# A change to a kernel

A Trainium2 kernel in raw Bass. Each change is traced through the code before it is run; then its result is given, and at the end why.

## The inputs

From the reference program:

~~~python
kernel_name = 'mk_flamingo_gated_d1_seqx_r8_9b2ece'
~~~

The reference program's inputs, by name, type and shape:

~~~text
x: float32 [2, 512, 128]
ctx_1024: float32 [2, 77, 128]
g_xattn: float32 [1]
g_ffn: float32 [1]
L0_xattn_Wq: float32 [128, 128]
L0_xattn_bq: float32 [128]
L0_xattn_Wk: float32 [128, 128]
L0_xattn_bk: float32 [128]
L0_xattn_Wv: float32 [128, 128]
L0_xattn_bv: float32 [128]
L0_ffn_w12: float32 [8, 512, 128]
L0_ffn_w3: float32 [8, 128, 256]
L0_ffn_gate_w: float32 [8, 128]
~~~

## The kernel

This version passes the check below. Parts that the changes do not touch are left out, as marked.

~~~python
import concourse.bass as bass
from concourse import mybir
from contextlib import ExitStack
F32 = mybir.dt.float32
F32R = mybir.dt.float32r
U32 = mybir.dt.uint32
ALU = mybir.AluOpType
ACT = mybir.ActivationFunctionType
AX = mybir.AxisListType
P = 128
B = 2
T = 4
TOK = P * T
D = 128
J = 77
E = 8
HALVES = 2 * E
WCOL = 3 * P
EPS = 1e-5
SCALE = float(D) ** -0.5
# ... lines 21 to 27 stand in the diff
RING = 8
SHORT = 4
DOWN_LAG = 8
SPLIT = 4
LOW_BY_VECTOR = STEPS - 1
# ... lines 33 to 47 stand in the diff
    x_rows = x.rearrange("b (p i) d -> b p i d", i=T)
    out_rows = out.rearrange("b (p i) d -> b p i d", i=T)
    with ExitStack() as ctx:
        def sb(name, shape, dt=F32):
            return ctx.enter_context(nc.sbuf_tensor(name, shape, dt))
        def bank(name):
            return ctx.enter_context(nc.psum_tensor(name, [P, 512], F32))
        def sem(name):
            return ctx.enter_context(nc.semaphore(name))
        par_a = sb("par_a", [P, COLS_A])
        par_q = sb("par_q", [P, D])
        par_b = sb("par_b", [P, COLS_B])
        w_raw = sb("w_raw", [P, HALVES, WCOL])
# ... lines 61 to 67 stand in the diff
        table_load = sb("table_load", [P, T])
        number = sb("number", [P, T, 2, E])
        sel = sb("sel", [2 * E, E])
        pick = sb("pick", [P, E, P], F32R)
        gates = sb("gates", [P, 2])
        half_gate = sb("half_gate", [P, 2])
        gate_pair = sb("gate_pair", [P, 2, E], F32R)
        wq_sum = sb("wq_sum", [P, 1])
        wq_centred = sb("wq_centred", [P, D])
# ... lines 77 to 83 stand in the diff
        rstd = sb("rstd", [P, 2 * B, T])
        x_col = sb("x_col", [P, B, TOK])
        sim = sb("sim", [P, B, T, J])
# ... lines 87 to 93 stand in the diff
        x2 = sb("x2", [P, B, T, D])
        x2_n = sb("x2_n", [P, B, T, D])
# ... lines 96 to 109 stand in the diff
        spread_1 = sb("spread_1", [P, E, TOK])
        silu = sb("silu", [P, SHORT, TOK])
# ... lines 112 to 115 left out
        y_col = x_col
        y_rest = x_col[:, 0]
        y_out = x2_n
        H1 = [bank("H1a"), bank("H1b")]
        H2 = [bank("H2a"), bank("H2b")]
        PB = [bank("PBa"), bank("PBb")]
        Y = [bank("Ya"), bank("Yb")]
        H1.append(PB[0])
        H2.append(PB[1])
# ... lines 125 to 136 stand in the diff
            return tiles(banks[b][i], n)[:, i]
        s_x = [sem("x_landed0"), sem("x_landed1")]
        s_par_a, s_par_q, s_par_b = sem("params_a_landed"), sem("params_q_landed"), sem("params_b_landed")
        s_w = [sem(f"weights_landed{q}") for q in range(len(PIECES))]
        s_out = sem("out_written")
        s_scratch, s_spread = sem("probs_in_scratch"), [sem(f"probs_spread{q}") for q in range(E // 2)]
# ... lines 143 to 149 stand in the diff
        s_sim, s_top, s_exp = sem("sim_psum"), sem("top_ready"), sem("exp_ready")
        s_et, s_ec, s_o = sem("exp_transposed_psum"), sem("exp_columns_ready"), sem("attended_psum")
# ... lines 152 to 157 stand in the diff
        s_silu, s_glu, s_hid = sem("silu_ready"), sem("glu_ready"), sem("hidden_ready")
        s_hhi, s_hlo, s_hlo_v = sem("hidden_hi_ready"), sem("hidden_lo_ready"), sem("hidden_lo_ready_vector")
        s_y = sem("y_added")
        s_whi, s_wlo = sem("w_hi_ready"), sem("w_lo_ready")
        s_yc, s_yt, s_fin = sem("y_columns_ready"), sem("y_transposed_psum"), sem("result_ready")
        block = ctx.enter_context(nc.Block())
        @block.sync
        def _(sp):
            sp.dma_start(x_in[:, 0], x_rows[0]).then_inc(s_x[0], 16)
            sp.dma_start(par_q[:], params_q).then_inc(s_par_q, 16)
            sp.dma_start(par_b[:], params_b).then_inc(s_par_b, 16)
            sp.dma_start(x_in[:, 1], x_rows[1]).then_inc(s_x[1], 16)
# ... lines 170 to 177 left out
            for q in range(E // 2):
                sp.dma_start(spread_1[:, 2 * q:2 * q + 2],
                             scratch[2 * q:2 * q + 2].unsqueeze(0).broadcast_to([P, 2, TOK])).then_inc(s_spread[q], 16)
            sp.wait_ge(s_fin, 1)
            sp.dma_start(out_rows[0], y_out[:, 0]).then_inc(s_out, 16)
            for half, rows in enumerate(HALF_TILES):
                sp.wait_ge(s_fin, 2 + 2 * half)
                sp.dma_start(out_rows[1][:, rows], y_out[:, 1, rows]).then_inc(s_out, 16)
# ... lines 186 to 199 stand in the diff
                               op=ALU.add).then_inc(s_const, 1)
            pool.wait_ge(s_const, 7)
            pool.tensor_copy(pick[0:2 * E], sel[:].unsqueeze(2).broadcast_to([2 * E, E, P])).then_inc(s_const, 1)
            def power(k, batch, which_tiles):
                pool.wait_ge(s_var, k + 1)
                pool.tensor_tensor(out=rstd[:, batch, which_tiles], in0=var_eps[:, batch, which_tiles],
                                   in1=minus_half[:, which_tiles], op=ALU.pow).then_inc(s_rstd, 1)
            def w_low(h):
                pool.wait_ge(s_whi, h + 1)
                pool.tensor_tensor(out=w_lo[:, h], in0=w_raw[:, h], in1=w_hi[:, h], op=ALU.subtract).then_inc(s_wlo, 1)
            def low_part(s):
# ... lines 211 to 213 left out
                pool.tensor_tensor(out=hid_lo[:, s % RING], in0=hid[:, s % SHORT], in1=hid_hi[:, s % RING],
                                   op=ALU.subtract).then_inc(s_hlo, 1)
            gate_w = par_b[:, C_GATE:C_GATE + E]
            pool.wait_ge(s_par_b, 16)
            pool.tensor_copy(gate_pair[:, 0], gate_w).then_inc(s_gp, 1)
# ... lines 219 to 231 stand in the diff
                w_low(h)
            power(4, 3, slice(0, T))
# ... lines 234 to 239 left out
            for s in range(6, STEPS):
# ... lines 241 to 243 left out
        def _(act):
            act.dma_start(par_a[:], params_a).then_inc(s_par_a, 16)
            act.wait_ge(s_const, 2)
            act.activation(table_load[:], minus_half[:], ACT.Exp)
            def w_high(h):
                if h == 0 or PIECE_OF[h] != PIECE_OF[h - 1]:
                    act.wait_ge(s_w[PIECE_OF[h]], 16)
                act.activation(w_hi[:, h], w_raw[:, h], ACT.Copy).then_inc(s_whi, 1)
            def x_columns(b):
                act.wait_ge(s_xt, b + 1)
                act.activation(x_col[:, b], ps_x[b][:], ACT.Copy).then_inc(s_xc, 1)
            def exps(b, i, tops):
                act.wait_ge(s_top, tops)
                act.activation(e_row[:, b, i], sim[:, b, i], ACT.Exp, bias=top[:, b, i:i + 1],
                               accum_out=e_sum[:, b, i:i + 1]).then_inc(s_exp, 1)
            def exp_columns(b, k, first, n):
                cols = slice(first * P, (first + n) * P)
                act.wait_ge(s_et, k + 1)
                act.activation(e_col[:, b, cols], ps_e[b][first][0:J, cols], ACT.Copy).then_inc(s_ec, 1)
            def x2_high(b, k, cols):
                act.wait_ge(s_x2t, k + 1)
# ... lines 265 to 271 stand in the diff
                    act.activation(prob_col[:], ps_prob[b][:], ACT.Copy).then_inc(s_pc, 1)
                else:
                    act.activation(prob_row[:], ps_prob[b][0:E], ACT.Copy).then_inc(s_pc, 1)
            def bring(g):
                e = g - E
                act.wait_ge(s_spread[e // 2], 16)
                act.wait_ge(s_hid, 2 * g - 2)
                act.activation(PB[g % 2][:], spread_1[:, e], ACT.Copy).then_inc(s_pb1, 1)
            act.wait_ge(s_kps, 1)
            act.activation(k_col[:], ps_k[:, 0:B * J], ACT.Identity, bias=par_a[:, C_BK:C_BK + 1]).then_inc(s_k, 1)
            act.wait_ge(s_aps, 1)
            act.activation(a_col[:], ps_a[:, 0:B * J], ACT.Copy, scale=SCALE).then_inc(s_a, 1)
            x_columns(0)
            act.wait_ge(s_cps, 1)
# ... lines 286 to 301 stand in the diff
            exps(1, 0, T + 1)
            exps(1, 1, T + 1)
            w_high(5)
            x2_high(0, 1, HALF_COLS[1])
# ... lines 306 to 311 stand in the diff
                    act.wait_ge(s_glu, s - SHORT + 1)
                act.activation(silu[:, s % SHORT], H1[bank_of(s)][:], ACT.Silu).then_inc(s_silu, 1)
            def hidden_high(s):
# ... lines 315 to 317 left out
                act.activation(hid_hi[:, s % RING], hid[:, s % SHORT], ACT.Copy).then_inc(s_hhi, 1)
            for s in range(STEPS):
                silu_step(s)
                for g in range(E, HALVES):
# ... lines 322 to 334 stand in the diff
                    for i in range(2 * (s - 8), 2 * (s - 8) + 2):
                        act.activation(x2_n[:, 1, i], x2[:, 1, i], ACT.Identity, bias=shift_n[:, i:i + 1],
                                       scale=rstd[:, 3, i:i + 1]).then_inc(s_xn, 1)
                if s == 11:
                    x2_high(1, 2, slice(0, TOK))
                if s == 14:
                    gap(1)
                if s == 17:
                    prob_columns(1)
# ... lines 344 to 350 stand in the diff
            act.wait_ge(s_yt, 1)
            act.wait_ge(s_y, STEPS - SPLIT + 2)
            act.activation(y_rest[:, HALF_COLS[1]], ps_rest[:, HALF_COLS[1]], ACT.Copy).then_inc(s_yc, 1)
        @block.vector
        def _(dve):
            links = [0]
            def note(instruction):
                links[0] += 1
                instruction.then_inc(s_chain, 1)
            def all_noted():
                dve.wait_ge(s_chain, links[0])
            def chain(instruction):
                note(instruction)
                all_noted()
            dve.memset(zeros_r[:].bitcast(F32), 0.0).then_inc(s_zeros, 1)
            dve.memset(prob_pair[:].rearrange("p i m -> p (i m)").bitcast(F32), 0.0).then_inc(s_zeros, 1)
            def part_stats(k, i, rows):
                note(dve.bn_stats(stats[:, k, i], rows))
            def variances(k, which_tiles):
                all_noted()
                for i in range(which_tiles.start, which_tiles.stop):
                    note(dve.bn_aggr(moments[:, k, i], stats[:, k, i]))
                all_noted()
                dve.tensor_tensor(var_eps[:, k, which_tiles], moments[:, k, which_tiles, 1], eps[:, which_tiles],
                                  ALU.add).then_inc(s_var, 1)
            def sim_tile(b, i):
                note(dve.scalar_tensor_tensor(out=sim[:, b, i], in0=tile_of(ps_sim, b, i, J),
                                              scalar=rstd[:, b, i:i + 1], in1=c_all[:, b], op0=ALU.mult, op1=ALU.add))
            def top_tiles(b, which_tiles, link):
# ... lines 380 to 395 stand in the diff
                                             op1=ALU.mult).then_inc(s_xn, 1)
            def x2_low(b, k, cols):
                dve.wait_ge(s_xhi, k + 1)
# ... lines 399 to 434 stand in the diff
                if s >= RING:
                    dve.wait_ge(s_hid, s - RING + 1)
                dve.tensor_tensor(glu[:, s % RING], silu[:, s % SHORT], H2[bank_of(s)][:], ALU.mult).then_inc(s_glu, 1)
            def hidden_step(s):
                dve.wait_ge(s_glu, s + 1)
                if s < HALVES:
                    dve.wait_ge(s_pb, s // 2 + 1)
                else:
                    dve.wait_ge(s_pb1, s // 2 + 1 - E)
                if s >= SHORT:
                    dve.wait_ge(s_hlo, s - SHORT + 1)
                dve.tensor_tensor(hid[:, s % SHORT], glu[:, s % RING], PB[s // 2 % 2][:], ALU.mult).then_inc(s_hid, 1)
            all_tiles = slice(0, T)
            dve.wait_ge(s_par_q, 16)
            chain(dve.reduce_sum(wq_sum[:], par_q[:], AX.X))
            dve.scalar_tensor_tensor(out=wq_centred[:], in0=wq_sum[:].broadcast_to([P, D]), scalar=-1.0 / D, in1=par_q[:],
                                     op0=ALU.mult, op1=ALU.add).then_inc(s_wq, 1)
            dve.wait_ge(s_x[0], 16)
            for i in range(T):
                part_stats(0, i, x_in[:, 0, i])
            dve.wait_ge(s_const, 4)
            variances(0, all_tiles)
# ... lines 457 to 462 stand in the diff
            sim_tile(0, 0)
            dve.wait_ge(s_sim, 2)
            sim_tile(0, 1)
            top_tiles(0, slice(0, 1), links[0] - 1)
            dve.wait_ge(s_sim, 3)
            sim_tile(0, 2)
            top_tiles(0, slice(1, 2), links[0] - 1)
            dve.wait_ge(s_sim, 4)
# ... lines 471 to 483 stand in the diff
            dve.wait_ge(s_o, 2)
            residual_tile(0, 1)
            dve.wait_ge(s_chain, links[0] - 1)
            part_stats(B, 0, x2[:, 0, 0])
# ... lines 488 to 527 stand in the diff
                    residual_tile(1, 1)
                if s == 4:
                    residual_tile(1, 2)
                    residual_tile(1, 3)
                    all_noted()
                    part_stats(B + 1, 0, x2[:, 1, 0])
                    part_stats(B + 1, 1, x2[:, 1, 1])
                if s == 5:
# ... lines 536 to 542 stand in the diff
                    dve.scalar_tensor_tensor(out=shift_n[:], in0=moments[:, B + 1, :, 0], scalar=-1.0, in1=rstd[:, B + 1],
                                             op0=ALU.mult, op1=ALU.mult).then_inc(s_nmr, 1)
                if s == 11:
                    x2_low(1, 2, slice(0, TOK))
                if s == 13:
                    best_two(1)
                if s == 14:
                    places(1)
                if s == 15:
                    probabilities(1)
# ... lines 553 to 560 stand in the diff
            dve.tensor_tensor(hid_lo[:, s % RING], hid[:, s % SHORT], hid_hi[:, s % RING].bitcast(F32),
                              ALU.subtract).then_inc(s_hlo_v, 1)
            dve.wait_ge(s_yt, 2)
            for rows in HALF_TILES:
                dve.tensor_tensor(y_out[:, 1, rows], x2[:, 1, rows], tiles(ps_fin[1])[:, rows], ALU.add).then_inc(s_fin, 1)
            dve.wait_ge(s_yt, 3)
            dve.wait_ge(s_fin, 3)
            dve.tensor_tensor(y_out[:, 1, rows], y_out[:, 1, rows], tiles(ps_fin[2])[:, rows], ALU.add).then_inc(s_fin, 1)
        @block.tensor
        def _(pe):
            def keep_warm(passes, bank_):
                zeros = zeros_r[:].unsqueeze(1).broadcast_to([P, TOK // P, P])
                for _ in range(passes):
                    pe.matmul(tiles(bank_), zeros_r[:], zeros, start=True, stop=True)
# ... lines 575 to 606 stand in the diff
                bank_ = (H1, H2)[part][bank_of(s)]
                weights_ = (w_lo if low else w_hi)[:, h, part * P:(part + 1) * P]
                return pe.matmul(bank_[:, cols], weights_, x_part[:, b, cols], start=start, stop=stop,
                                 skip_group_check=True)
            def up(s):
# ... lines 612 to 616 left out
                if s >= 3:
                    pe.wait_ge(s_glu, s - 2 if s < 5 else s - 1)
                for part, ready in enumerate((s_h1, s_h2)):
                    up_part(s, part, False, x2_hi, start=True)
                    up_part(s, part, False, x2_lo)
                    up_part(s, part, True, x2_hi, stop=True).then_inc(ready, 1)
# ... lines 623 to 628 stand in the diff
            def down(s, cols=slice(0, TOK), rest=False):
                b, h = divmod(s, HALVES)
                bank_ = ps_rest if rest else Y[b]
                first = s == STEPS - SPLIT if rest else h == 0
                w3 = slice(2 * P, 3 * P)
# ... lines 634 to 637 left out
                pe.matmul(bank_[:, cols], w_hi[:, h, w3], hid_hi[:, s % RING, cols], start=first, stop=False,
                          skip_group_check=True)
                pe.matmul(bank_[:, cols], w_hi[:, h, w3], hid_lo[:, s % RING, cols], start=False, stop=False,
                          skip_group_check=True)
                return pe.matmul(bank_[:, cols], w_lo[:, h, w3], hid_hi[:, s % RING, cols], start=False, stop=True,
                                 skip_group_check=True)
# ... lines 644 to 650 stand in the diff
            ctx_col = par_a[:, C_CTX:C_CTX + B * J]
            pe.wait_ge(s_par_a, 16)
            pe.matmul(ps_k[:, 0:B * J], par_a[:, C_WK:C_WK + D], ctx_col, start=True, stop=True).then_inc(s_kps, 1)
            pe.wait_ge(s_const, 3)
            x_transposes(0)
            pe.wait_ge(s_k, 1)
            pe.wait_ge(s_wq, 1)
# ... lines 658 to 672 stand in the diff
                pe.wait_ge(s_exp, i + 1)
                return exp_transpose(0, i)
            exp_transpose_0(0).then_inc(s_et, 1)
            exp_transpose_0(1).then_inc(s_et, 1)
            pe.wait_ge(s_v, 1)
# ... lines 678 to 689 stand in the diff
            last.then_inc(s_sim, 1)
            x2_transpose(0, 0)
            x2_transpose(0, 1).then_inc(s_x2t, 1)
# ... lines 693 to 702 stand in the diff
            x2_transpose(0, 2)
            x2_transpose(0, 3).then_inc(s_x2t, 1)
            pe.wait_ge(s_xlo, 1)
# ... lines 706 to 713 stand in the diff
                up_part(0, part, True, x2_hi, second)
# ... lines 715 to 721 stand in the diff
                up_part(1, part, True, x2_hi, second, stop=True).then_inc(ready, 1)
            for s in range(STEPS):
                if s >= 2:
                    up(s)
                if s == 1:
                    pe.wait_ge(s_exp, 2 * T)
                    for i in range(T):
                        last = exp_transpose(1, i)
                    last.then_inc(s_et, 1)
                if s == 2:
                    pe.wait_ge(s_ec, 4)
# ... lines 733 to 739 stand in the diff
                    if spread_step(g) == s:
# ... lines 741 to 743 left out
                if s == 10:
                    for i in range(T):
                        last = x2_transpose(1, i)
# ... lines 747 to 753 stand in the diff
                    y_transposes(0, y_col[:, 0], slice(0, T))
            for s in range(STEPS - DOWN_LAG, STEPS - SPLIT):
                down(s).then_inc(s_y, 1)
            for s in range(STEPS - SPLIT, STEPS):
                last = down(s, HALF_COLS[0])
            last.then_inc(s_y, 1)
            pe.wait_ge(s_glu, STEPS)
            for s in range(STEPS - SPLIT, STEPS):
                last = down(s, HALF_COLS[1], rest=True)
                if s == STEPS - 2:
                    y_transposes(1, y_col[:, 1], slice(0, T))
            last.then_inc(s_y, 1)
            y_transposes(2, y_rest, HALF_TILES[1])
def kernel(x, ctx_1024, g_xattn, g_ffn, L0_xattn_Wq, L0_xattn_bq, L0_xattn_Wk, L0_xattn_bk, L0_xattn_Wv,
           L0_xattn_bv, L0_ffn_w12, L0_ffn_w3, L0_ffn_gate_w):
    import numpy as np
    import concourse.bacc as bacc
    from concourse.bass_utils import run_bass_kernel_spmd
    keys = [
        L0_xattn_Wk, np.reshape(np.transpose(ctx_1024, (2, 0, 1)), (D, B * J)),
        np.reshape(L0_xattn_bk, (D, 1)), np.reshape(L0_xattn_bq, (D, 1)),
    ]
# ... lines 776 to 782 stand in the diff
    w3 = np.transpose(np.reshape(L0_ffn_w3, (E, D, 2, P)), (3, 0, 2, 1))
    weights = np.concatenate([np.reshape(w12, (P, HALVES, 2 * P)), np.reshape(w3, (P, HALVES, P))], axis=2)
    arrays = {
        "x": np.ascontiguousarray(x),
        "params_a": np.ascontiguousarray(np.concatenate(keys, axis=1)),
        "params_q": np.ascontiguousarray(np.transpose(L0_xattn_Wq)),
        "params_b": np.ascontiguousarray(np.concatenate(others, axis=1)),
        "weights": np.ascontiguousarray(weights),
# ... lines 791 to 794 left out
    out = nc.dram_tensor("out", (B, TOK, D), F32, kind="ExternalOutput").ap()
# ... lines 796 to 799 left out
~~~

## The check

Each version is built for the chip and then run in the instruction-level simulator with its race detector on. The run must end, and the outputs must be finite and agree with the reference within bounds. A version can fail by a data race, a semaphore race, a deadlock, NaN or inf, wrong values, a read of memory that it has not written, or a refusal by the build. The simulator fills memory that was never written with NaN and refuses most reads of bytes that still belong to an earlier tile.

## Change 1, to the kernel above

~~~diff
--- before.py
+++ after.py
@@ -21,7 +21,8 @@
 C_WK, C_CTX, C_BK, C_BQ = 0, D, D + B * J, D + B * J + 1
 COLS_A = C_BQ + 1
 C_WV, C_GATE, C_GX, C_GF, C_BV = 0, D, D + E, D + E + 1, D + E + 2
-COLS_B = C_BV + D
+COLS_B = C_BV + 1
+DX = D + E
 PIECES = (2, 2, 4, 4, 4)
 PIECE_OF = [q for q, n in enumerate(PIECES) for _ in range(n)]
 STEPS = B * HALVES
@@ -33,15 +34,17 @@
 HALF_COLS = [slice(0, TOK // 2), slice(TOK // 2, TOK)]
 HALF_TILES = [slice(0, T // 2), slice(T // 2, T)]
 def hid_done(s):
-    if s < 5:
+    if s < 4:
         return 0
-    if s <= 18:
-        return s - 4
-    late = {19: 16, 20: 17, 21: 18, 22: 20, 23: 21}
-    return late.get(s, s - 2 if s < 27 else s - 1)
+    if s <= 16:
+        return s - 3
+    late = {17: 14, 18: 14, 19: 16, 20: 17, 21: 18, 22: 20, 23: 21, 24: 22, 25: 24, 26: 25, 27: 27}
+    return late.get(s, s)
+def high_done(s):
+    return hid_done(s - 1) if s < 29 else s
 def spread_step(g):
-    late = {0: 5, 1: 5, 8: 20, 9: 22, 10: 23, 11: 24, 12: 26, 13: 28, 14: 30, 15: 31}
-    return late.get(g, 2 * g + 4)
+    late = {0: 4, 1: 5, 8: 20, 9: 22, 10: 23, 11: 24, 12: 25, 13: 26, 14: 28, 15: 30}
+    return late.get(g, 2 * g + 3)
 def bank_of(s):
     return s if s < 3 else (s - 3) % 2
 def build(nc, x, params_a, params_q, params_b, weights, out, scratch):
@@ -61,7 +64,10 @@
         w_hi = sb("w_hi", [P, HALVES, WCOL], F32R)
         w_lo = sb("w_lo", [P, HALVES, WCOL], F32R)
         x_in = sb("x_in", [P, B, T, D])
-        ident = sb("ident", [P, P])
+        id_gate = sb("id_gate", [P, DX])
+        ident = id_gate[:, 0:D]
+        gate_c = id_gate[:, D:DX]
+        centre = sb("centre", [P, P])
         zeros_r = sb("zeros_r", [P, P], F32R)
         minus_half = sb("minus_half", [P, T])
         eps = sb("eps", [P, T])
@@ -77,7 +83,9 @@
         k_col = sb("k_col", [P, B * J])
         a_col = sb("a_col", [P, B * J])
         c_all = sb("c_all", [P, B, J])
-        v_row = sb("v_row", [J, B, D])
+        v_col = sb("v_col", [P, B * J])
+        v_row = sb("v_row", [J, B, DX])
+        xg = sb("xg", [P, T, E])
         stats = sb("stats", [P, 2 * B, T, 6])
         moments = sb("moments", [P, 2 * B, T, 2])
         var_eps = sb("var_eps", [P, 2 * B, T])
@@ -87,7 +95,6 @@
         top = sb("top", [P, B, T])
         e_row = sb("e_row", [P, B, T, J])
         e_sum = sb("e_sum", [P, B, T])
-        e_scale = sb("e_scale", [P, B, T])
         e_inv = sb("e_inv", [P, B, T])
         shift_n = sb("shift_n", [P, T])
         e_col = sb("e_col", [J, B, TOK])
@@ -96,14 +103,10 @@
         x2_hi = sb("x2_hi", [P, B, TOK], F32R)
         x2_lo = sb("x2_lo", [P, B, TOK], F32R)
         sc = sb("sc", [P, B, T, E])
-        best = sb("best", [P, B, T, E])
-        which = sb("which", [P, B, T, E], U32)
-        hot = sb("hot", [P, B, T, 2, E])
         diff = sb("diff", [P, B, T])
         half_tanh = sb("half_tanh", [P, B, T])
         p12 = sb("p12", [P, B, T, 2])
-        pr = sb("pr", [P, B, T, 2, E])
-        prob = sb("prob", [P, B, T, E])
+        prob_1 = sb("prob_1", [P, T, E])
         prob_pair = sb("prob_pair", [P, T, P], F32R)
         prob_col = sb("prob_col", [P, TOK], F32R)
         prob_row = sb("prob_row", [E, TOK])
@@ -125,12 +128,20 @@
         def tiles(b_, n=D):
             return b_[:, 0:T * n].rearrange("p (i n) -> p i n", n=n)
         ps_k, ps_a, ps_c, ps_v = H1[0], H1[1], H2[0], H2[1]
+        ps_vc, ps_g, ps_xg = H2[1], H2[1][:, 2 * P:2 * P + E], PB[1]
         ps_x = [PB[0], Y[1]]
         ps_sim = [[PB[1], Y[0], H1[0], H1[1]], [Y[1]] * T]
         ps_e = [[PB[0], H1[0], PB[0], PB[0]], [Y[1]] * T]
         ps_o = [[H1[1], H2[0], Y[0], H2[1]], [Y[1]] * T]
         ps_x2 = [[PB[1], PB[1], PB[0], PB[0]], [Y[1]] * T]
-        ps_gate, ps_prob = [Y[0], Y[1]], [Y[0], Y[1]]
+        ps_gate, ps_prob = Y[1], [Y[0], Y[1]]
+        room = [Y[b][:, 160:] for b in range(B)]
+        best = [r[:, 0:32].rearrange("p (i e) -> p i e", e=E) for r in room]
+        which = [r[:, 32:64].bitcast(U32).rearrange("p (i e) -> p i e", e=E) for r in room]
+        hot = [r[:, 64:128].rearrange("p (i r e) -> p i r e", r=2, e=E) for r in room]
+        pr = [r[:, 128:192].rearrange("p (i r e) -> p i r e", r=2, e=E) for r in room]
+        prob_0 = room[0][:, 192:224].rearrange("p (i e) -> p i e", e=E)
+        gap_0 = room[0][:, 224:228]
         ps_rest = H1[bank_of(STEPS - 2)]
         ps_fin = [Y[0], H2[bank_of(STEPS - 2)], H1[bank_of(STEPS - 1)]]
         def tile_of(banks, b, i, n=D):
@@ -143,7 +154,9 @@
         s_const, s_zeros, s_gates, s_gp = sem("pool_consts"), sem("zeros_ready"), sem("gates_ready"), sem("gate_pair_ready")
         s_kps, s_k, s_wq = sem("k_psum"), sem("k_ready"), sem("wq_centred_ready")
         s_aps, s_a, s_cps, s_c = sem("a_psum"), sem("a_ready"), sem("c_psum"), sem("c_ready")
-        s_vps, s_v = sem("v_psum"), sem("v_ready")
+        s_vcps, s_vc, s_vps, s_v = sem("v_columns_psum"), sem("v_columns_ready"), sem("v_psum"), sem("v_ready")
+        s_centre, s_gps, s_g = sem("centre_ready"), sem("gate_psum"), sem("gate_ready")
+        s_xgps, s_xg, s_sc0 = sem("x_gate_psum"), sem("x_gate_ready"), sem("scores_ready0")
         s_chain = sem("vector_chain")
         s_var, s_rstd = sem("variance_ready"), sem("rstd_ready")
         s_xt, s_xc = sem("x_transposed_psum"), sem("x_columns_ready")
@@ -152,6 +165,7 @@
         s_xn, s_nmr = sem("x2_normed_ready"), sem("minus_mean_rstd_ready")
         s_x2t, s_xhi, s_xlo = sem("x2_transposed_psum"), sem("x2_hi_ready"), sem("x2_lo_ready")
         s_sc, s_diff, s_gap = sem("gate_scores_psum"), sem("score_gap_ready"), sem("gap_tanh_ready")
+        s_p12 = sem("two_probs_ready")
         s_pp, s_pt, s_pc = sem("prob_pair_ready"), sem("probs_transposed_psum"), sem("prob_columns_ready")
         s_h1, s_h2, s_pb = sem("h1_psum"), sem("h2_psum"), sem("probs_spread_psum")
         s_pb1 = sem("probs_brought_psum")
@@ -186,14 +200,16 @@
             sp.wait_ge(s_out, 16 * 3)
         @block.gpsimd
         def _(pool):
-            pool.memset(ident[:], 0.0).then_inc(s_const, 1)
+            pool.memset(ident, 0.0).then_inc(s_const, 1)
             pool.memset(minus_half[:], -0.5).then_inc(s_const, 1)
             pool.wait_ge(s_const, 2)
-            pool.affine_select(out=ident[:], in_=ident[:], compare_op=ALU.not_equal, fill=1.0, base=0,
+            pool.affine_select(out=ident, in_=ident, compare_op=ALU.not_equal, fill=1.0, base=0,
                                pattern=[[-1, P]], channel_multiplier=1).then_inc(s_const, 1)
             pool.memset(eps[:], EPS).then_inc(s_const, 1)
             pool.iota(number[:], pattern=[[0, T], [0, 2], [1, E]], base=0, channel_multiplier=0,
                       allow_small_or_imprecise_dtypes=True).then_inc(s_const, 1)
+            pool.wait_ge(s_const, 3)
+            pool.tensor_scalar(centre[:], ident, -1.0 / D, None, ALU.add).then_inc(s_centre, 1)
             pool.memset(pick[:].rearrange("p e m -> p (e m)").bitcast(F32), 0.0).then_inc(s_const, 1)
             pool.wait_ge(s_const, 6)
             pool.tensor_tensor(out=sel[:], in0=ident[0:2 * E, 0:E], in1=ident[0:2 * E, E:2 * E],
@@ -219,13 +235,13 @@
             pool.wait_ge(s_gp, 1)
             pool.tensor_tensor(out=gate_pair[:, 1], in0=gate_w, in1=gate_pair[:, 0], op=ALU.subtract).then_inc(s_gp, 1)
             power(0, 0, slice(0, T))
+            power(1, 1, slice(0, T))
             w_low(0)
             w_low(1)
             pool.wait_ge(s_gates, 1)
             pool.tensor_scalar(half_gate[:, 0:1], gates[:, 1:2], 0.5, None, ALU.mult).then_inc(s_gp, 1)
             pool.tensor_scalar(half_gate[:, 1:2], gates[:, 1:2], -0.5, None, ALU.mult).then_inc(s_gp, 1)
-            power(1, 2, HALF_TILES[0])
-            power(2, 1, slice(0, T))
+            power(2, 2, HALF_TILES[0])
             power(3, 2, HALF_TILES[1])
             pool.wait_ge(s_xn, T)
             for h in range(2, 11):
@@ -265,7 +281,12 @@
                 act.activation(x2_hi[:, b, cols], ps_x2[b][2 * k % T][:, cols], ACT.Copy).then_inc(s_xhi, 1)
             def gap(b):
                 act.wait_ge(s_diff, b + 1)
-                act.activation(half_tanh[:, b], diff[:, b], ACT.Tanh, scale=0.5).then_inc(s_gap, 1)
+                act.activation(half_tanh[:, b], diff[:, b], ACT.Tanh, scale=-0.5).then_inc(s_gap, 1)
+                act.wait_ge(s_gp, 4)
+                act.wait_ge(s_gap, b + 1)
+                for r in range(2):
+                    act.activation(p12[:, b, :, r], half_tanh[:, b], ACT.Identity, bias=half_gate[:, 0:1],
+                                   scale=half_gate[:, 1 - r:2 - r]).then_inc(s_p12, 1)
             def prob_columns(b):
                 act.wait_ge(s_pt, b + 1)
                 if b == 0:
@@ -286,16 +307,20 @@
             act.activation(c_all[:].rearrange("p b j -> p (b j)"), ps_c[:, 0:B * J], ACT.Copy, scale=SCALE).then_inc(s_c, 1)
             act.wait_ge(s_par_b, 16)
             act.activation(gates[:], par_b[:, C_GX:C_GX + 2], ACT.Tanh).then_inc(s_gates, 1)
+            act.wait_ge(s_vcps, 1)
+            act.activation(v_col[:], ps_vc[:, 0:B * J], ACT.Identity, bias=par_b[:, C_BV:C_BV + 1]).then_inc(s_vc, 1)
             w_high(0)
-            w_high(1)
             exps(0, 0, 1)
             exps(0, 1, 2)
             exp_columns(0, 0, 0, 1)
             exp_columns(0, 1, 1, 1)
             exps(0, 2, 3)
             exps(0, 3, 4)
+            act.wait_ge(s_xgps, 1)
+            act.activation(xg[:].rearrange("p i e -> p (i e)"), ps_xg[:, 0:T * E], ACT.Copy).then_inc(s_xg, 1)
             exp_columns(0, 2, 2, 2)
             x_columns(1)
+            w_high(1)
             for h in range(2, 5):
                 w_high(h)
             x2_high(0, 0, HALF_COLS[0])
@@ -306,6 +331,7 @@
             exps(1, 2, T + 2)
             exps(1, 3, T + 2)
             act.activation(table_load[:], minus_half[:], ACT.Silu)
+            exp_columns(1, 3, 0, T)
             def silu_step(s):
                 act.wait_ge(s_h1, s + 1)
                 if s >= SHORT:
@@ -322,13 +348,12 @@
                     if spread_step(g) == s:
                         bring(g)
                 if s == 0:
-                    exp_columns(1, 3, 0, T)
                     gap(0)
                 if 6 + s < HALVES:
                     w_high(6 + s)
-                if s == 4:
+                if s == 3:
                     prob_columns(0)
-                for j in range(hid_done(s - 2) if s >= 2 else 0, hid_done(s - 1) if s >= 1 else 0):
+                for j in range(high_done(s - 1) if s else 0, high_done(s) if s else 0):
                     hidden_high(j)
                 if s in (8, 9):
                     act.wait_ge(s_nmr, 1)
@@ -344,7 +369,7 @@
                 if s == 24:
                     act.wait_ge(s_y, HALVES)
                     act.activation(y_col[:, 0], Y[0][:], ACT.Copy).then_inc(s_yc, 1)
-            for j in range(hid_done(STEPS - 2), STEPS):
+            for j in range(high_done(STEPS - 1), STEPS):
                 hidden_high(j)
             act.wait_ge(s_y, STEPS - SPLIT + 1)
             act.activation(y_col[:, 1], Y[1][:], ACT.Copy).then_inc(s_yc, 1)
@@ -380,16 +405,17 @@
                 dve.wait_ge(s_chain, link)
                 dve.tensor_reduce(top[:, b, which_tiles], sim[:, b, which_tiles], AX.X, ALU.max,
                                   negate=True).then_inc(s_top, 1)
-            def scales(b, which_tiles):
-                n = which_tiles.stop - which_tiles.start
-                chain(dve.reciprocal(e_inv[:, b, which_tiles], e_sum[:, b, which_tiles]))
-                note(dve.tensor_tensor(e_scale[:, b, which_tiles], e_inv[:, b, which_tiles],
-                                       gates[:, 0:1].broadcast_to([P, n]), ALU.mult))
+            def inverses(b, which_tiles):
+                note(dve.reciprocal(e_inv[:, b, which_tiles], e_sum[:, b, which_tiles]))
             def residual_tile(b, i):
-                note(dve.scalar_tensor_tensor(out=x2[:, b, i], in0=tile_of(ps_o, b, i), scalar=e_scale[:, b, i:i + 1],
-                                              in1=x_in[:, b, i], op0=ALU.mult, op1=ALU.add))
+                rows = ps_o[0][i][:, 0:D] if b == 0 else tile_of(ps_o, b, i)
+                note(dve.scalar_tensor_tensor(out=x2[:, b, i], in0=rows, scalar=e_inv[:, b, i:i + 1], in1=x_in[:, b, i],
+                                              op0=ALU.mult, op1=ALU.add))
+            def score_0(i):
+                dve.scalar_tensor_tensor(out=sc[:, 0, i], in0=ps_o[0][i][:, D:DX], scalar=e_inv[:, 0, i:i + 1], in1=xg[:, i],
+                                         op0=ALU.mult, op1=ALU.add).then_inc(s_sc0, 1)
             def normalise_half(half):
-                dve.wait_ge(s_rstd, 2 + 2 * half)
+                dve.wait_ge(s_rstd, 3 + half)
                 for i in range(2 * half, 2 * half + 2):
                     dve.scalar_tensor_tensor(out=x2_n[:, 0, i], in0=x2[:, 0, i], scalar=moments[:, B, i, 0:1],
                                              in1=rstd[:, B, i:i + 1].broadcast_to([P, D]), op0=ALU.subtract,
@@ -399,36 +425,41 @@
                 dve.tensor_tensor(x2_lo[:, b, cols], ps_x2[b][2 * k % T][:, cols], x2_hi[:, b, cols].bitcast(F32),
                                   ALU.subtract).then_inc(s_xlo, 1)
             def best_two(b):
-                dve.wait_ge(s_sc, b + 1)
-                pair = tiles(ps_gate[b], 2 * E).rearrange("p i (r e) -> p i e r", e=E)
-                chain(dve.tensor_reduce(sc[:, b], pair, AX.X, ALU.add))
+                if b == 1:
+                    dve.wait_ge(s_sc, 1)
+                    pair = tiles(ps_gate, 2 * E).rearrange("p i (r e) -> p i e r", e=E)
+                    note(dve.tensor_reduce(sc[:, 1], pair, AX.X, ALU.add))
+                    all_noted()
+                else:
+                    dve.wait_ge(s_sc0, T)
                 for i in range(T):
-                    note(dve.max(best[:, b, i], sc[:, b, i]))
+                    note(dve.max(best[b][:, i], sc[:, b, i]))
                 all_noted()
-                dve.tensor_tensor(diff[:, b], best[:, b, :, 1], best[:, b, :, 0], ALU.subtract).then_inc(s_diff, 1)
+                if b == 0:
+                    chain(dve.tensor_reduce(gap_0, best[0][:, :, 0:2], AX.X, ALU.subtract))
+                    dve.tensor_tensor(diff[:, 0], gap_0, rstd[:, B], ALU.mult).then_inc(s_diff, 1)
+                else:
+                    dve.tensor_reduce(diff[:, 1], best[1][:, :, 0:2], AX.X, ALU.subtract).then_inc(s_diff, 1)
             def places(b):
                 for i in range(T):
-                    note(dve.max_index(which[:, b, i], best[:, b, i], sc[:, b, i]))
+                    note(dve.max_index(which[b][:, i], best[b][:, i], sc[:, b, i]))
                 all_noted()
-                note(dve.tensor_tensor(hot[:, b], number[:], which[:, b, :, 0:2].unsqueeze(3).broadcast_to([P, T, 2, E]),
+                note(dve.tensor_tensor(hot[b], number[:], which[b][:, :, 0:2].unsqueeze(3).broadcast_to([P, T, 2, E]),
                                        ALU.is_equal))
             def probabilities(b):
-                dve.wait_ge(s_gap, b + 1)
-                dve.wait_ge(s_gp, 4)
-                for r in range(2):
-                    note(dve.scalar_tensor_tensor(out=p12[:, b, :, r], in0=half_tanh[:, b],
-                                                  scalar=half_gate[:, 1 - r:2 - r],
-                                                  in1=half_gate[:, 0:1].broadcast_to([P, T]), op0=ALU.mult, op1=ALU.add))
+                dve.wait_ge(s_p12, 2 * b + 2)
                 all_noted()
-                chain(dve.tensor_tensor(pr[:, b], hot[:, b], p12[:, b].unsqueeze(3).broadcast_to([P, T, 2, E]), ALU.mult))
+                chain(dve.tensor_tensor(pr[b], hot[b], p12[:, b].unsqueeze(3).broadcast_to([P, T, 2, E]), ALU.mult))
+                both = pr[b].rearrange("p i r e -> p i e r")
                 if b == 0:
-                    note(dve.tensor_tensor(prob_pair[:, :, 0:E], pr[:, b, :, 0], pr[:, b, :, 1], ALU.add))
-                    note(dve.tensor_tensor(prob[:, b], pr[:, b, :, 0], pr[:, b, :, 1], ALU.add))
+                    with nc.allow_low_precision(reason="the rounded part; the rest goes to the other half of the pair"):
+                        note(dve.tensor_reduce(prob_pair[:, :, 0:E], both, AX.X, ALU.add))
+                    note(dve.tensor_reduce(prob_0, both, AX.X, ALU.add))
                     all_noted()
-                    dve.tensor_tensor(prob_pair[:, :, E:2 * E], prob[:, b], prob_pair[:, :, 0:E].bitcast(F32),
+                    dve.tensor_tensor(prob_pair[:, :, E:2 * E], prob_0, prob_pair[:, :, 0:E].bitcast(F32),
                                       ALU.subtract).then_inc(s_pp, 1)
                 else:
-                    dve.tensor_tensor(prob[:, b], pr[:, b, :, 0], pr[:, b, :, 1], ALU.add).then_inc(s_pp, 1)
+                    dve.tensor_reduce(prob_1[:], both, AX.X, ALU.add).then_inc(s_pp, 1)
             def glu_step(s):
                 dve.wait_ge(s_silu, s + 1)
                 dve.wait_ge(s_h2, s + 1)
@@ -457,6 +488,9 @@
             dve.wait_ge(s_x[1], 16)
             for i in range(T):
                 part_stats(1, i, x_in[:, 1, i])
+            variances(1, all_tiles)
+            dve.wait_ge(s_gps, 1)
+            dve.tensor_copy(gate_c, ps_g).then_inc(s_g, 1)
             dve.wait_ge(s_c, 1)
             dve.wait_ge(s_rstd, 1)
             dve.wait_ge(s_sim, 1)
@@ -471,13 +505,12 @@
             sim_tile(0, 3)
             top_tiles(0, slice(2, 3), links[0] - 1)
             top_tiles(0, slice(3, 4), links[0])
-            dve.wait_ge(s_par_b, 16)
+            dve.wait_ge(s_gates, 1)
             dve.wait_ge(s_vps, 1)
-            dve.tensor_tensor(v_row[:], ps_v[0:J, 0:B * D].rearrange("p (b n) -> p b n", n=D),
-                              par_b[0:J, C_BV:C_BV + D].unsqueeze(1).broadcast_to([J, B, D]), ALU.add).then_inc(s_v, 1)
-            dve.wait_ge(s_gates, 1)
+            dve.tensor_scalar(v_row[:], ps_v[0:J, 0:B * DX].rearrange("p (b n) -> p b n", n=DX), gates[0:J, 0:1], None,
+                              ALU.mult).then_inc(s_v, 1)
             dve.wait_ge(s_exp, 2)
-            scales(0, HALF_TILES[0])
+            inverses(0, HALF_TILES[0])
             all_noted()
             dve.wait_ge(s_o, 1)
             residual_tile(0, 0)
@@ -488,40 +521,46 @@
             dve.wait_ge(s_chain, links[0] - 1)
             part_stats(B, 1, x2[:, 0, 1])
             variances(B, HALF_TILES[0])
-            variances(1, all_tiles)
             dve.wait_ge(s_exp, T)
-            scales(0, HALF_TILES[1])
+            inverses(0, HALF_TILES[1])
+            dve.wait_ge(s_o, 2)
+            dve.wait_ge(s_xg, 1)
+            score_0(0)
+            score_0(1)
             all_noted()
             dve.wait_ge(s_o, 3)
             residual_tile(0, 2)
             residual_tile(0, 3)
-            normalise_half(0)
             all_noted()
             part_stats(B, 2, x2[:, 0, 2])
+            normalise_half(0)
             part_stats(B, 3, x2[:, 0, 3])
             variances(B, HALF_TILES[1])
+            score_0(2)
+            score_0(3)
             x2_low(0, 0, HALF_COLS[0])
-            dve.wait_ge(s_rstd, 3)
+            normalise_half(1)
+            dve.wait_ge(s_rstd, 2)
             dve.wait_ge(s_sim, 5)
             sim_tile(1, 0)
             sim_tile(1, 1)
             top_tiles(1, HALF_TILES[0], links[0])
-            normalise_half(1)
+            x2_low(0, 1, HALF_COLS[1])
             sim_tile(1, 2)
             sim_tile(1, 3)
             top_tiles(1, HALF_TILES[1], links[0])
-            x2_low(0, 1, HALF_COLS[1])
             dve.wait_ge(s_const, 5)
             best_two(0)
+            places(0)
             for s in range(STEPS):
+                if s >= 28:
+                    hidden_step(s - 1)
                 glu_step(s)
                 if s == 0:
-                    places(0)
-                if s == 1:
                     probabilities(0)
                 if s == 3:
                     dve.wait_ge(s_exp, 2 * T)
-                    scales(1, all_tiles)
+                    inverses(1, all_tiles)
                     dve.wait_ge(s_o, 4)
                     all_noted()
                     residual_tile(1, 0)
@@ -536,7 +575,7 @@
                     part_stats(B + 1, 2, x2[:, 1, 2])
                     part_stats(B + 1, 3, x2[:, 1, 3])
                     variances(B + 1, all_tiles)
-                for j in range(hid_done(s - 1) if s else 0, hid_done(s)):
+                for j in range(hid_done(s - 1) if s else 0, hid_done(s) if s < 28 else 0):
                     hidden_step(j)
                 if s == 7:
                     dve.wait_ge(s_rstd, 5)
@@ -553,8 +592,7 @@
                 if s == 26:
                     dve.wait_ge(s_yt, 1)
                     dve.tensor_tensor(y_out[:, 0], x2[:, 0], tiles(ps_fin[0]), ALU.add).then_inc(s_fin, 1)
-            for j in range(hid_done(STEPS - 1), STEPS):
-                hidden_step(j)
+            hidden_step(STEPS - 1)
             s = LOW_BY_VECTOR
             dve.wait_ge(s_hhi, s + 1)
             dve.wait_ge(s_y, s - RING + 1)
@@ -575,32 +613,34 @@
             def x_transposes(b):
                 pe.wait_ge(s_x[b], 16)
                 for i in range(T):
-                    last = pe.transpose(tiles(ps_x[b])[:, i], x_in[:, b, i], ident[:])
+                    last = pe.transpose(tiles(ps_x[b])[:, i], x_in[:, b, i], ident)
                 last.then_inc(s_xt, 1)
             def score(b, i):
                 return pe.matmul(tile_of(ps_sim, b, i, J), x_col[:, b, i * P:(i + 1) * P],
                                  a_col[:, b * J:(b + 1) * J], start=True, stop=True)
             def exp_transpose(b, i):
-                return pe.transpose(tile_of(ps_e, b, i)[0:J], e_row[:, b, i], ident[:])
+                return pe.transpose(tile_of(ps_e, b, i)[0:J], e_row[:, b, i], ident)
             def attend(b, i):
-                return pe.matmul(tile_of(ps_o, b, i), e_col[:, b, i * P:(i + 1) * P], v_row[:, b], start=True, stop=True)
+                n = DX if b == 0 else D
+                rows = ps_o[0][i][:, 0:DX] if b == 0 else tile_of(ps_o, b, i)
+                return pe.matmul(rows, e_col[:, b, i * P:(i + 1) * P], v_row[:, b, 0:n], start=True, stop=True)
             def x2_transpose(b, i):
                 pe.wait_ge(s_xn, b * T + i + 1)
-                return pe.transpose(tile_of(ps_x2, b, i), x2_n[:, b, i], ident[:])
-            def gate_scores(b, which_tiles):
-                for i in range(which_tiles.start, which_tiles.stop):
-                    gate = tiles(ps_gate[b], 2 * E)[:, i]
+                return pe.transpose(tile_of(ps_x2, b, i), x2_n[:, b, i], ident)
+            def gate_scores():
+                for i in range(T):
+                    gate = tiles(ps_gate, 2 * E)[:, i]
                     cols = slice(i * P, (i + 1) * P)
-                    pe.matmul(gate, x2_hi[:, b, cols], gate_pair[:].rearrange("p r e -> p (r e)"), start=True, stop=False)
-                    last = pe.matmul(gate[:, 0:E], x2_lo[:, b, cols], gate_pair[:, 0], start=False, stop=True)
+                    pe.matmul(gate, x2_hi[:, 1, cols], gate_pair[:].rearrange("p r e -> p (r e)"), start=True, stop=False)
+                    last = pe.matmul(gate[:, 0:E], x2_lo[:, 1, cols], gate_pair[:, 0], start=False, stop=True)
                 return last
             def prob_transposes(b):
                 pe.wait_ge(s_pp, b + 1)
                 for i in range(T):
                     if b == 0:
-                        last = pe.transpose(tiles(ps_prob[b])[:, i], prob_pair[:, i].bitcast(F32), ident[:])
+                        last = pe.transpose(tiles(ps_prob[b])[:, i], prob_pair[:, i].bitcast(F32), ident)
                     else:
-                        last = pe.transpose(tiles(ps_prob[b])[0:E, i], prob[:, b, i], ident[:])
+                        last = pe.transpose(tiles(ps_prob[b])[0:E, i], prob_1[:, i], ident)
                 last.then_inc(s_pt, 1)
             def up_part(s, part, low, x_part, cols=slice(0, TOK), start=False, stop=False):
                 b, h = divmod(s, HALVES)
@@ -623,6 +663,7 @@
             def spread(g):
                 if g == 0:
                     pe.wait_ge(s_pc, 1)
+                    pe.wait_ge(s_glu, 3)
                 if g >= 2:
                     pe.wait_ge(s_hid, 2 * g - 2)
                 pe.matmul(PB[g % 2][:], pick[:, g], prob_col[:], start=True, stop=True).then_inc(s_pb, 1)
@@ -644,7 +685,7 @@
             def y_transposes(k, columns, rows):
                 pe.wait_ge(s_yc, k + 1)
                 for i in range(rows.start, rows.stop):
-                    last = pe.transpose(tiles(ps_fin[k])[:, i], columns[:, i * P:(i + 1) * P], ident[:])
+                    last = pe.transpose(tiles(ps_fin[k])[:, i], columns[:, i * P:(i + 1) * P], ident)
                 last.then_inc(s_yt, 1)
             pe.wait_ge(s_zeros, 1)
             keep_warm(6, Y[0])
@@ -658,15 +699,18 @@
             pe.matmul(ps_a[:, 0:B * J], wq_centred[:], k_col[:], start=True, stop=True).then_inc(s_aps, 1)
             pe.matmul(ps_c[:, 0:B * J], par_a[:, C_BQ:C_BQ + 1].broadcast_to([P, P]), k_col[:],
                       start=True, stop=True).then_inc(s_cps, 1)
-            keep_warm(1, Y[0])
+            pe.wait_ge(s_par_b, 16)
+            pe.matmul(ps_vc[:, 0:B * J], par_b[:, C_WV:C_WV + D], ctx_col, start=True, stop=True).then_inc(s_vcps, 1)
+            pe.wait_ge(s_centre, 1)
+            pe.matmul(ps_g, centre[:], par_b[:, C_GATE:C_GATE + E], start=True, stop=True).then_inc(s_gps, 1)
             pe.wait_ge(s_xc, 1)
             pe.wait_ge(s_a, 1)
             for i in range(T):
                 score(0, i).then_inc(s_sim, 1)
-            x_transposes(1)
-            pe.wait_ge(s_par_b, 16)
+            pe.wait_ge(s_vc, 1)
+            pe.wait_ge(s_g, 1)
             for b in range(B):
-                last = pe.matmul(ps_v[0:J, b * D:(b + 1) * D], ctx_col[:, b * J:(b + 1) * J], par_b[:, C_WV:C_WV + D],
+                last = pe.matmul(ps_v[0:J, b * DX:(b + 1) * DX], v_col[:, b * J:(b + 1) * J], id_gate[:],
                                  start=True, stop=True)
             last.then_inc(s_vps, 1)
             def exp_transpose_0(i):
@@ -678,12 +722,16 @@
             for i in range(2):
                 pe.wait_ge(s_ec, i + 1)
                 attend(0, i).then_inc(s_o, 1)
+            for i in range(T):
+                last = pe.matmul(ps_xg[:, i * E:(i + 1) * E], x_col[:, 0, i * P:(i + 1) * P], gate_c, start=True, stop=True)
+            last.then_inc(s_xgps, 1)
             exp_transpose_0(2)
             exp_transpose_0(3).then_inc(s_et, 1)
+            x_transposes(1)
             pe.wait_ge(s_ec, 3)
             attend(0, 2)
             attend(0, 3).then_inc(s_o, 1)
-            keep_warm(2, PB[0])
+            keep_warm(1, PB[0])
             pe.wait_ge(s_xc, 2)
             for i in range(T):
                 last = score(1, i)
@@ -693,10 +741,12 @@
             first, second = HALF_COLS
             pe.wait_ge(s_wlo, 1)
             pe.wait_ge(s_xhi, 1)
+            pe.wait_ge(s_sc0, 2)
             for part in range(2):
                 up_part(0, part, False, x2_hi, first, start=True)
                 up_part(0, part, True, x2_hi, first)
             pe.wait_ge(s_wlo, 2)
+            pe.wait_ge(s_sc0, 4)
             for part in range(2):
                 up_part(1, part, False, x2_hi, first, start=True)
                 up_part(1, part, True, x2_hi, first)
@@ -706,8 +756,6 @@
             for part in range(2):
                 up_part(0, part, False, x2_lo, first, stop=True)
                 up_part(1, part, False, x2_lo, first, stop=True)
-            pe.wait_ge(s_gp, 2)
-            gate_scores(0, HALF_TILES[0])
             pe.wait_ge(s_xhi, 2)
             for part in range(2):
                 up_part(0, part, False, x2_hi, second, start=True)
@@ -715,7 +763,6 @@
             pe.wait_ge(s_xlo, 2)
             for part, ready in enumerate((s_h1, s_h2)):
                 up_part(0, part, False, x2_lo, second, stop=True).then_inc(ready, 1)
-            gate_scores(0, HALF_TILES[1]).then_inc(s_sc, 1)
             for part, ready in enumerate((s_h1, s_h2)):
                 up_part(1, part, False, x2_hi, second, start=True)
                 up_part(1, part, False, x2_lo, second)
@@ -733,7 +780,7 @@
                     for i in range(T):
                         last = attend(1, i)
                     last.then_inc(s_o, 1)
-                if s == 4:
+                if s == 3:
                     prob_transposes(0)
                     pe.wait_ge(s_const, 8)
                 for g in range(E):
@@ -747,7 +794,8 @@
                     last.then_inc(s_x2t, 1)
                 if s == 12:
                     pe.wait_ge(s_xlo, 3)
-                    gate_scores(1, slice(0, T)).then_inc(s_sc, 1)
+                    pe.wait_ge(s_gp, 2)
+                    gate_scores().then_inc(s_sc, 1)
                 if s == 16:
                     prob_transposes(1)
                 if s == 25:
@@ -776,7 +824,7 @@
     others = [
         L0_xattn_Wv, np.transpose(L0_ffn_gate_w),
         np.broadcast_to(np.reshape(g_xattn, (1, 1)), (D, 1)), np.broadcast_to(np.reshape(g_ffn, (1, 1)), (D, 1)),
-        np.broadcast_to(np.reshape(L0_xattn_bv, (1, D)), (D, D)),
+        np.reshape(L0_xattn_bv, (D, 1)),
     ]
     w12 = np.reshape(L0_ffn_w12, (E, 2, 2, P, D))
     w12 = np.transpose(w12, (4, 0, 2, 1, 3))
~~~

### Trace

1. The hunks in order.
- Constants: `COLS_B` becomes `C_BV + 1`, and `DX` is 136. `hid_done`, `high_done` and `spread_step` are rescheduled.
- SBUF: `id_gate` (views `ident`, `gate_c`), `centre`, `v_col`, wider `v_row`, `xg` and `prob_1` are new. `e_scale` is gone.
- PSUM: `ps_vc` and `ps_g` are in H2[1], and `ps_xg` is in PB[1]. `best`, `which`, `hot`, `pr`, `prob_0` and `gap_0` are in Y[b] from column 160.
- Semaphores: s_vcps, s_vc, s_centre, s_gps, s_g, s_xgps, s_xg, s_sc0 and s_p12.
- Pool: `centre` is new, and the powers are reordered.
- ACT: `gap` also makes `p12`; `v_col` and `xg` are new; `w_high(1)` and `exp_columns(1,3)` move.
- DVE: inverses, `score_0`, reduce-subtract and the hidden order change.
- PE: `ps_vc`, `ps_g` and `ps_xg` matmuls are new, `x_transposes(1)` moves, and batch 0 gate scores are dropped.
- Host: `bv` becomes one column.

2. Is the batch 0 score still right? `centre` is I - 1/D, so `gate_c` holds the centred gate weights. `v_row` is gate times [v + bv, (v + bv)·gate_c]. `score_0` gives e_inv·(e·that) + x·gate_c, which is the centred x2 score without rstd. rstd is positive, so the order holds, and the gap is multiplied by rstd. The gap changes sign and the tanh scale becomes -0.5, so p12 is unchanged, provided the reduce folds first minus second.

3. Are the PSUM operands legal? `hot` reads `number` (SBUF) and `which` (PSUM). `pr` reads `hot` (PSUM) and `p12` (SBUF). The last subtract reads `prob_0` (PSUM) and `prob_pair` (SBUF). Each takes one PSUM tensor. `max_index` reads `best` and `sc`, which the Trainium skill's VectorE page splits into two one-input instructions. All writes are four bytes wide. Room ends at column 160 + 228 = 388. The F32R reduce sits in `allow_low_precision`. No refusal follows.

4. Does Y[0] room collide? `attend(0, 2)` writes columns 0:136, and `best_two(0)` waits s_sc0 4. PE next writes Y[0] in `prob_transposes(0)`, which waits s_pp 1, incremented by the last reader of `prob_0`. For Y[1], `gate_scores` fills 0:64 and increments s_sc, `best_two(1)` waits for 1, and `prob_transposes(1)` waits s_pp 2. Both banks close.

5. Variances and rstd: s_var now counts batch 0, batch 1, half 0, half 1, batch B+1 as 1 to 5. `power(1,1)`, `power(2,2)`, `power(3,2)` and `power(4,3)` wait 2, 3, 4, 5. `normalise_half` waits 3 and 4, and the batch 1 sims wait 2. The counts agree.

6. Can Pool stall at `w_low(1)`? It needs s_whi 2, which ACT gives after `x_columns(1)`. That needs s_xt 2, which PE gives after `exp_transpose_0(3)`. PE gets there through s_v, s_ec 1 and 2, and s_exp 4, none of which need `power(2)`. Before that ACT waits s_xgps, which follows `attend(0, 1)` on PE. No cycle.

7. Does early `exp_columns(1, 3, 0, T)` block? It waits s_et 4, issued at PE step 1 after s_exp 8. PE's earlier waits (s_xhi 2, s_xlo 2) need `x2_high(0, 1)`, ahead of it on ACT, and `x2_low(0, 1)`, which follows s_top T+1 on DVE. All are met.

8. Hidden schedule. First trip: DVE step 4 runs hidden 0, needing s_pb 1 from `spread(0)` at PE step 4, whose s_pc 1 comes from ACT step 3. Middle: `spread(7)` at 17 waits s_hid 12, reached at DVE step 15. ACT step 25 `bring(12)` waits s_hid 22, and hid_done(24) = 22. Step 30 `bring(15)` waits 28, met by hidden 27 at DVE step 28. The last: hidden 27 to 30 precede glu 28 to 31, then hidden 31. `high_done(28)` is 27 and `high_done(29)` is 29, so ACT takes highs 27 and 28 at step 29, 29 at step 30, 30 at step 31 and 31 afterwards. Each index occurs once and no wait is circular.

9. Bank reuse by `ps_xg`: PE writes PB[1] after the sim read. `x2_transpose(0, 0)` next writes PB[1] after s_xn 1, and DVE's `normalise_half(0)` comes after its `wait_ge(s_xg, 1)`. `up_part` into H1[0]/H2[0] waits s_sc0 2, and into H1[1]/H2[1] s_sc0 4. These cover the new columns 128:136.

10. H2[1] early on. PE: `pe.matmul(ps_vc[:, 0:B * J], ...).then_inc(s_vcps, 1)`, then `pe.wait_ge(s_centre, 1)`, then `pe.matmul(ps_g, ...).then_inc(s_gps, 1)`. ps_vc is H2[1] columns 0:154, and ps_g is columns 256:264 of the same bank, on all partitions. ACT: `act.wait_ge(s_vcps, 1)` and then the Identity read of ps_vc, incrementing s_vc. Does anything order the ps_g write against that read? s_centre comes from Pool after `ident` and knows nothing of ACT. `pe.wait_ge(s_vc, 1)` stands only later, before ps_v. The ACT read waits s_vcps, not s_gps. So the pair is unordered.

11. Do disjoint columns save it? The Trainium skill's PSUM page says a TensorE write and a ScalarE access to one bank and quadrant collide even at disjoint columns, and asks for guarding by bank. DVE's `dve.tensor_copy(gate_c, ps_g)` waits s_gps and likewise is unordered with ACT's read of the bank; two engines' reads collide too. The later ps_v write waits both s_vc and s_g, so it is safe.

12. Does timing keep them apart? ACT has c_all and the tanh of gates before v_col, while ps_g is only eight columns, so ps_g may finish before ACT begins. That is a matter of schedule and no semaphore enforces it. DVE's copy can also fall in ACT's read.

13. Weighing: values, operands, counts and liveness close. The one open place is H2[1], where the ps_g write and its copy are unordered with the ACT read of ps_vc. A detector that goes by ordering at bank level would report it; one that looks only at bytes or at actual overlap may let it through. The forecast is a PSUM bank conflict, held with moderate confidence.

Verdict before the run: it fails with a data race (chance of passing: 47 in 100).

### Result

The version failed with a data race.

~~~text
PsumBankConflict: PSUM bank conflict (core 0): Activation READ(H2b) and the earlier PE WRITE(H2b) both use PSUM bank 3, partitions 0-31, and nothing orders them: the earlier instruction is PE instruction #15 and engine Activation is only synchronized with PE instructions through #14.
Prior Instruction I-993 :  PE Matmult wait:S[centre_ready]>=1 out=[dt.float32@H2b_set+256:[[512, 128], [1, 8]]] in=[dt.float32@par_b_set+128:[[139, 128], [1, 8]], dt.float32@centre_set:[[128, 128], [1, 128]]] start_tensor_calc=True stop_tensor_calc=True tile_size=(128, 128) tile_position=(0, 0)  update:S[gate_psum]++1
Current Instruction I-244 : ACT Activation wait:S[v_columns_psum]>=1 out=[dt.float32@v_col_set:[[154, 128], [1, 154]]] in=[dt.float32@H2b_set:[[512, 128], [1, 154]], dt.float32@par_b_set+138:[[139, 128], [1, 1]], 1, 0] func=ActivationFunctionType.Identity  update:S[v_columns_ready]++1
~~~

## Trying a fix

Steps 10 and 11 name this fault: I-993, the `ps_g` write at `H2b_set+256`, and I-244, ACT's 154-column read, share bank 3. ACT knows PE only through #14, `ps_vc`; the write is #15. A repair can put the write after `s_vc`, which also orders DVE's copy.

~~~diff
--- before.py
+++ after.py
@@ -703,4 +703,5 @@
             pe.matmul(ps_vc[:, 0:B * J], par_b[:, C_WV:C_WV + D], ctx_col, start=True, stop=True).then_inc(s_vcps, 1)
             pe.wait_ge(s_centre, 1)
+            pe.wait_ge(s_vc, 1)
             pe.matmul(ps_g, centre[:], par_b[:, C_GATE:C_GATE + E], start=True, stop=True).then_inc(s_gps, 1)
             pe.wait_ge(s_xc, 1)
@@ -708,5 +709,4 @@
             for i in range(T):
                 score(0, i).then_inc(s_sim, 1)
-            pe.wait_ge(s_vc, 1)
             pe.wait_ge(s_g, 1)
             for b in range(B):
~~~

ACT's read now ends before `ps_g` is written, and the DVE copy follows through `s_gps`. `s_vc` needs `s_xt`, `s_cps`, `s_par_b` and `s_vcps`, none of which depends on `ps_g`, so no cycle arises. The later `ps_v` write stays behind the moved wait. What remains is a fault hidden until now: the subtracting reduce's sign, or the new PSUM scratch in Y. The traced counts and bank handovers look sound, so a pass is likelier than not. Chance of passing: 74 in 100.

The patched version passed the check.

The run confirms the cure, though not on a chip: the bank's two readers and its `ps_g` write are now ordered, and the result agrees with the reference. The wait gives up the overlap of the `ps_g` write with ACT's read, and it also holds `score(0, i)` behind `s_vc`. The `ps_g` matmul could instead stand after the scores, between the waits on `s_vc` and `s_g`. That order was not run, and DVE, which copies `ps_g` before `sim_tile(0, 0)`, would still wait for it.

## Why change 1 failed

The deciding rule stands on the Trainium skill's PSUM page: two engines that access one bank and quadrant at the same time collide even on disjoint columns. Before the change, `ps_v` was the only result that the printed lines put in H2[1] ahead of `attend(0, 3)`, and DVE's read waited on `s_vps`, which the last of its matmuls incremented. The change put `ps_vc`, read by ACT, and `ps_g`, read by DVE, in that bank, and ACT's wait on `s_vcps` does not count the `ps_g` write.

On a chip (not run), the skill page says such an overlap raises `PSUM_COLLISION` and mostly spoils the read. Nothing prevents the overlap, though timing may avoid it on a given run.

The trace in hindsight. The trace's forecast was right. Step 10 decided it by finding that `s_vcps` releases ACT before `ps_g` is written, and step 11 supplied the bank rule. The result settles the doubt of step 13: the check works by bank and missing order, not by bytes. The same bank sharing by DVE's copy, named in step 11, was not reported; in the patched version the moved wait orders it too. The proviso of step 2, that the reduce folds first minus second, was a guess; those lines stay in the patched version, whose outputs agree with the reference. Step 8 rested partly on the left-out waits of `hidden_high`, and step 4 on left-out lines of `down`.

To carry over. When a new matmul result is placed in free columns of a PSUM bank that another engine reads or writes in the same 32-partition quadrant, check that a wait orders the two accesses: an increment on the earlier matmul does not cover the later one, and disjoint columns do not help.
